# Last query group's rotary buffers moved into retired weight space, its copies rescheduled, and three odd probability casts moved from ScalarE to VectorE

A Trainium2 kernel in raw Bass, reviewed for correctness before it was run.

## The reference

~~~python
import numpy as np
import jax
import jax.numpy as jnp
def _softmax(x, axis=-1):
    return jax.nn.softmax(x, axis=axis)
def _gelu(x):
    return jax.nn.gelu(x, approximate=True)
def _silu(x):
    return jax.nn.silu(x)
def _sigmoid(x):
    return jax.nn.sigmoid(x)
def _layernorm(x, axis=-1, eps=1e-05):
    m = jnp.mean(x, axis=axis, keepdims=True)
    v = jnp.var(x, axis=axis, keepdims=True)
    return (x - m) / jnp.sqrt(v + eps)
def _scatter_add(tgt, idx, src, axis=0):
    return tgt.at[idx].add(src)
def _segment_sum(src, seg, n):
    return jax.ops.segment_sum(src, seg, n)
kernel_name = 'mk_seq_postln_d1_jaxref_r8_73e5c8'
def setup_inputs(seed: int=0):
    np.random.seed(seed)
    _w = jnp.asarray
    def _L0_attn_setup():
        import jax, jax.numpy as jnp
        import numpy as np
        B, S, D = (1, 256, 256)
        KV_RANK, Q_RANK = (64, 192)
        H, HKV = (16, 16)
        DR, DN, DV = (64, 128, 128)
        THETA = 10000.0
        def _rope_tables(seq_len, dim):
            inv_freq = 1.0 / THETA ** (jnp.arange(0, dim, 2, dtype=jnp.float32) / dim)
            ang = jnp.arange(seq_len, dtype=jnp.float32)[:, None] * inv_freq[None, :]
            return (jnp.cos(ang), jnp.sin(ang))
        def _apply_rope(t, cos, sin):
            te, to = (t[..., 0::2], t[..., 1::2])
            c, s = (cos[None, :, None, :], sin[None, :, None, :])
            re = te * c - to * s
            ro = te * s + to * c
            return jnp.stack([re, ro], axis=-1).reshape(t.shape)
        key = jax.random.key(seed)
        ks = jax.random.split(key, 9)
        w = lambda k, i, o: jax.random.normal(k, (i, o), jnp.float32) * 0.02
        return {'x': jax.random.normal(ks[0], (B, S, D), jnp.float32), 'w_dkv': w(ks[1], D, KV_RANK), 'w_kr': w(ks[2], D, DR), 'w_uk': w(ks[3], KV_RANK, HKV * DN), 'w_uv': w(ks[4], KV_RANK, HKV * DV), 'w_dq': w(ks[5], D, Q_RANK), 'w_qr': w(ks[6], Q_RANK, H * DR), 'w_uq': w(ks[7], Q_RANK, H * DN), 'w_o': w(ks[8], H * DV, D)}
    _L0_attn_in = _L0_attn_setup()
    def _L0_ffn_setup():
        import jax, jax.numpy as jnp
        import numpy as np
        D_MODEL = 256
        HIDDEN = int(2 * D_MODEL * 4 / 3)
        def ternary_quant(w):
            s = jnp.mean(jnp.abs(w))
            q = jnp.clip(jnp.round(w / s), -1.0, 1.0) * s
            return w + jax.lax.stop_gradient(q - w)
        key = jax.random.key(seed)
        k0, k1, k2, k3 = jax.random.split(key, 4)
        x = jax.random.normal(k0, (4, 512, D_MODEL), dtype=jnp.float32)
        std_in = 1.0 / np.sqrt(D_MODEL)
        std_h = 1.0 / np.sqrt(HIDDEN)
        w1 = jax.random.uniform(k1, (HIDDEN, D_MODEL), jnp.float32, -std_in, std_in)
        w3 = jax.random.uniform(k2, (HIDDEN, D_MODEL), jnp.float32, -std_in, std_in)
        w2 = jax.random.uniform(k3, (D_MODEL, HIDDEN), jnp.float32, -std_h, std_h)
        return {'x': x, 'w1': w1, 'w3': w3, 'w2': w2}
    _L0_ffn_in = _L0_ffn_setup()
    _d = {'L0_attn_x': _L0_attn_in['x'], 'L0_attn_w_dkv': _L0_attn_in['w_dkv'], 'L0_attn_w_kr': _L0_attn_in['w_kr'], 'L0_attn_w_uk': _L0_attn_in['w_uk'], 'L0_attn_w_uv': _L0_attn_in['w_uv'], 'L0_attn_w_dq': _L0_attn_in['w_dq'], 'L0_attn_w_qr': _L0_attn_in['w_qr'], 'L0_attn_w_uq': _L0_attn_in['w_uq'], 'L0_attn_w_o': _L0_attn_in['w_o'], 'L0_ffn_w1': _L0_ffn_in['w1'], 'L0_ffn_w3': _L0_ffn_in['w3'], 'L0_ffn_w2': _L0_ffn_in['w2']}
    _x0 = _d['L0_attn_x']
    _d['L0_attn_x'] = jax.random.normal(jax.random.fold_in(jax.random.key(seed), 1), (2, 1024, 256), dtype=_x0.dtype)
    del _x0
    return _d
def reference(L0_attn_x, L0_attn_w_dkv, L0_attn_w_kr, L0_attn_w_uk, L0_attn_w_uv, L0_attn_w_dq, L0_attn_w_qr, L0_attn_w_uq, L0_attn_w_o, L0_ffn_w1, L0_ffn_w3, L0_ffn_w2):
    def _L0_attn_ref(x, w_dkv, w_kr, w_uk, w_uv, w_dq, w_qr, w_uq, w_o):
        import jax, jax.numpy as jnp
        import numpy as np
        B, S, D = (1, 256, 256)
        KV_RANK, Q_RANK = (64, 192)
        H, HKV = (16, 16)
        DR, DN, DV = (64, 128, 128)
        THETA = 10000.0
        def _rope_tables(seq_len, dim):
            inv_freq = 1.0 / THETA ** (jnp.arange(0, dim, 2, dtype=jnp.float32) / dim)
            ang = jnp.arange(seq_len, dtype=jnp.float32)[:, None] * inv_freq[None, :]
            return (jnp.cos(ang), jnp.sin(ang))
        def _apply_rope(t, cos, sin):
            te, to = (t[..., 0::2], t[..., 1::2])
            c, s = (cos[None, :, None, :], sin[None, :, None, :])
            re = te * c - to * s
            ro = te * s + to * c
            return jnp.stack([re, ro], axis=-1).reshape(t.shape)
        b, s, d = x.shape
        cos, sin = _rope_tables(s, DR)
        c_kv = x @ w_dkv
        c_q = x @ w_dq
        k_r = _apply_rope((x @ w_kr).reshape(b, s, 1, DR), cos, sin)
        k_r = jnp.broadcast_to(k_r, (b, s, HKV, DR))
        k_n = (c_kv @ w_uk).reshape(b, s, HKV, DN)
        k = jnp.concatenate([k_r, k_n], axis=-1)
        q_r = _apply_rope((c_q @ w_qr).reshape(b, s, H, DR), cos, sin)
        q_n = (c_q @ w_uq).reshape(b, s, H, DN)
        q = jnp.concatenate([q_r, q_n], axis=-1)
        v = (c_kv @ w_uv).reshape(b, s, HKV, DV)
        scale = 1.0 / jnp.sqrt(jnp.float32(DR + DN))
        scores = jnp.einsum('bqhd,bkhd->bhqk', q, k) * scale
        attn = jax.nn.softmax(scores, axis=-1)
        out = jnp.einsum('bhqk,bkhd->bqhd', attn, v)
        out = out.reshape(b, s, H * DV)
        return out @ w_o
    def _L0_ffn_ref(x, w1, w3, w2):
        import jax, jax.numpy as jnp
        import numpy as np
        D_MODEL = 256
        HIDDEN = int(2 * D_MODEL * 4 / 3)
        def ternary_quant(w):
            s = jnp.mean(jnp.abs(w))
            q = jnp.clip(jnp.round(w / s), -1.0, 1.0) * s
            return w + jax.lax.stop_gradient(q - w)
        w1q = ternary_quant(w1)
        w3q = ternary_quant(w3)
        w2q = ternary_quant(w2)
        h1 = jnp.einsum('bsd,hd->bsh', x, w1q)
        h3 = jnp.einsum('bsd,hd->bsh', x, w3q)
        g = jax.nn.silu(h1) * h3
        return jnp.einsum('bsh,dh->bsd', g, w2q)
    x = L0_attn_x
    x = _layernorm(x + _L0_attn_ref(x, L0_attn_w_dkv, L0_attn_w_kr, L0_attn_w_uk, L0_attn_w_uv, L0_attn_w_dq, L0_attn_w_qr, L0_attn_w_uq, L0_attn_w_o), axis=-1)
    x = _layernorm(x + _L0_ffn_ref(x, L0_ffn_w1, L0_ffn_w3, L0_ffn_w2), axis=-1)
    return x
_drawn_inputs = setup_inputs
def setup_inputs(seed=0):
    import zlib
    import numpy as np
    out = dict(_drawn_inputs(seed))
    spreads = {}
    factors = {'L0_attn_w_dkv': 8.0,
     'L0_attn_w_kr': 8.0,
     'L0_attn_w_uk': 8.0,
     'L0_attn_w_uv': 8.0,
     'L0_attn_w_dq': 8.0,
     'L0_attn_w_qr': 8.0,
     'L0_attn_w_uq': 8.0,
     'L0_attn_w_o': 8.0}
    for name, (base, spread) in spreads.items():
        noise = np.random.default_rng([zlib.crc32(name.encode()), seed]).standard_normal(out[name].shape)
        drawn = base * np.exp(spread * noise) if base else spread * noise
        out[name] = jnp.asarray(drawn.astype(out[name].dtype))
    for name, factor in factors.items():
        out[name] = (out[name] * factor).astype(out[name].dtype)
    return out
~~~

## The kernel before

This version passed the check below.

Parts that the change does not touch are left out, as marked.

~~~python
import math
from contextlib import ExitStack
import numpy as np
import concourse.bass as bass
from concourse import mybir
B, S, D = 2, 1024, 256
H, DR, DN, DV = 16, 64, 128, 128
KVR, QR = 64, 192
HID = 682
THETA = 10000.0
EPS = 1e-5
P = 128
QT = S // P
KT = S // P
KC = D // P
PAIRS = H // 2
HALF = S // 2
GROUPS = 4
HT = -(-HID // P)
LAST = HID - (HT - 1) * P
W = 3 * HT * D
PROB_UP_LOG = 14.0 * math.log(2.0)
TILES = 4 * 4
DEEP = 4
KP = 2
KD = KT - KP
LSTEPS = 12
WARM = 24
FULL = 2.0 ** 15
EXP0, PT0, PTL0, PV0, OUT0, ROW0, Y0, STORED0, READ0 = 3, DEEP, 1, 2, 1, 1, 2, 1, 1
def rope_tables():
    inv = np.float32(1.0) / np.float32(THETA) ** (np.arange(0, DR, 2, dtype=np.float32) / np.float32(DR))
    ang = np.arange(S, dtype=np.float32)[:, None] * inv[None, :].astype(np.float32)
    cos = np.cos(ang.astype(np.float64)).astype(np.float32).T
    sin = np.sin(ang.astype(np.float64)).astype(np.float32).T
    return np.ascontiguousarray(np.tile(cos, (4, 1))), np.ascontiguousarray(np.tile(sin, (4, 1)))
def build(nc, x, w_dkv, w_kr, w_uk, w_uv, w_dq, w_qr, w_uq, w_o, w1, w3, w2, cos, sin, out):
    F = mybir.dt.float32
    R = mybir.dt.float32r
    F16 = mybir.dt.float16
    I32 = mybir.dt.int32
    ALU = mybir.AluOpType
    ACT = mybir.ActivationFunctionType
    AX = mybir.AxisListType
    SCALE = 1.0 / math.sqrt(DR + DN)
# ... lines 46 to 48 left out
    ternary = nc.dram_tensor("ternary", [P, W], F, kind="Internal").ap()
    wq_low = nc.dram_tensor("wq_low", [P, H * 2 * P], F, kind="Internal").ap()
    wvo_low = nc.dram_tensor("wvo_low", [P, PAIRS * D], F, kind="Internal").ap()
    ctx = ExitStack()
    with ctx:
        def sem(name):
            return ctx.enter_context(nc.semaphore(name))
        def sb(stack, name, shape, dt):
            return stack.enter_context(nc.sbuf_tensor(name, shape, dt))
        base = -(-nc.sbuf_base // 64) * 64
        arena = sb(ctx, "arena", [P, (nc.sbuf_usable_end - base) // 4 - 32], F)
        top = [0]
        def lay(start, *tensors):
            made, at = [], start
            for name, shape, dt in tensors:
                made.append(nc.alloc_sbuf_tensor_at(name, shape, dt, offset=base + at))
                at += -(-math.prod(shape[1:]) * (2 if dt == F16 else 4) // 64) * 64
            top[0] = max(top[0], at)
            return made, at
        (ident, Wvo_hi, Wq_hi, Wq_lo), K_AT = lay(
            0, ("ident", [P, P], F), ("Wvo_hi", [P, PAIRS, D], R),
            ("Wq_hi", [P, H, 2, P], R), ("Wq_lo", [P, H, 2, P], R))
        (Wvo_lo, xr), AT = lay(
            K_AT - H * 2 * P * 4, ("Wvo_lo", [P, PAIRS, D], R), ("xr", [P, QT, D], F))
        assert AT <= K_AT
        (K_hi, K_lo, V_hi, V_lo, ones_b, bounds, halves, scales, small, den, rden, rden_wide, rden_row, stats, mv, ve_rstd), QO_AT = lay(
            K_AT, ("K_hi", [P, S], F16), ("K_lo", [P, S], F16),
            ("V_hi", [P, KT, KVR], F16), ("V_lo", [P, KT, KVR], F16),
            ("ones_b", [P, P], F), ("bounds", [P, 16], F), ("halves", [P, 16], F), ("scales", [P, 16], F),
            ("small", [P, 16], F), ("den", [P, 2, 2, 4], F), ("rden", [P, 2, 2, 4], F),
            ("rden_wide", [P, 4, 2, KVR], F),
            ("rden_row", [P, HALF], F),
            ("stats", [P, QT, 6], F), ("mv", [P, QT, 2], F), ("ve_rstd", [P, 2, QT], F))
        limits, sums = bounds[:, 0:8], bounds[:, 8:16]
# ... lines 83 to 99 left out
        PT_END = SHARED_AT + 2 * 2 * 2 * KD * HALF * 2
# ... lines 101 to 150 left out
        Sa = ctx.enter_context(nc.psum_tensor("Sa", [P, S], F))
        Sb = ctx.enter_context(nc.psum_tensor("Sb", [P, S], F))
        Ta = ctx.enter_context(nc.psum_tensor("Ta", [P, HALF], F))
        Tb = ctx.enter_context(nc.psum_tensor("Tb", [P, HALF], F))
        OO = ctx.enter_context(nc.psum_tensor("OO", [P, S], F))
        Oa, Ob = OO[:, 0:HALF], OO[:, HALF:S]
        SS, TS, OS = (Sa, Sb), (Ta, Tb), (Oa, Ob)
        S_BANKS, T_BANK, O_BANK, ROW_BANK = (Sa, Sb, OO), Ta, Tb, Sb[:, 0:HALF]
        ROW_SLOT = 7
# ... lines 160 to 163 left out
        SQ = (Sa[:, 0:HALF], Sa[:, HALF:S], Sb[:, 0:HALF], Sb[:, HALF:S])
        Y_BANKS = (SQ[2], SQ[3], Ta[:, :], Tb[:, :]) * 2
        X_BANKS = (Oa, Ob, SQ[0], SQ[1])
        FF = (SQ[2], SQ[3], Ta[:, :], Tb[:, :])
# ... lines 168 to 189 left out
        turned_out = (sem("even_out"), sem("odd_out"))
        lat_hi, lat_lo, lat_moved = sem("lat_hi"), sem("lat_lo"), sem("lat_moved")
        rope_hi, rope_lo = sem("rope_hi"), (sem("even_lo"), sem("odd_lo"))
        w_max, x_sq, x_max, x_row, x_top = sem("w_max"), sem("x_sq"), sem("x_max"), sem("x_row"), sem("x_top")
        lim_pow, w_sq = sem("lim_pow"), sem("w_sq")
        ones_ready, sums_ps, lim_step = sem("ones_ready"), sem("sums_ps"), sem("lim_step")
        row_max = sem("row_max")
        scores_ready, max_ready, exp_done = sem("scores_ready"), sem("max_ready"), sem("exp_done")
        pt_ps, pt_hi, pt_lo = sem("pt_ps"), sem("pt_hi"), sem("pt_lo")
        part_hi, part_lo = sem("part_hi"), sem("part_lo")
        part_in = tuple(sem(f"part_in{i}") for i in range(DEEP))
        wq_out, wq_in, wq_ready = sem("wq_out"), sem("wq_in"), sem("wq_ready")
        pv_done, rden_ready, row_ps, row_ready = sem("pv_done"), sem("rden_ready"), sem("row_ps"), sem("row_ready")
        wide_ready = sem("wide_ready")
        out_ready, out_hi, out_lo = sem("out_ready"), sem("out_hi"), sem("out_lo")
        wvo_in = sem("wvo_in")
        xr_in, tt_in = sem("xr_in"), sem("tt_in")
        att_ps, att_res, ln_step, ln_pow = sem("att_ps"), sem("att_res"), sem("ln_step"), sem("ln_pow")
        x1_ready, x1T_ps, x1T_hid, x1T_lod = sem("x1_ready"), sem("x1T_ps"), sem("x1T_hid"), sem("x1T_lod")
# ... lines 209 to 217 left out
        def _(sp):
# ... lines 219 to 246 left out
            for b in range(B):
# ... lines 248 to 268 left out
                    sp.wait_ge(att_res, (b - 1) * 48 + 24)
                    sp.dma_start(Wq_lo[:, :, :, :].rearrange("p h c m -> p (h c m)").bitcast(F), wq_low).then_inc(wq_in, 16)
                    sp.wait_ge(wq_in, 16)
                    sp.sem_inc(wq_ready, 1)
                sp.wait_ge(k_lat_hi, b + 1)
                sp.dma_start_transpose(V_hi[:, :, :], K_hi[64:128, :]).then_inc(v_in, 16)
                sp.wait_ge(k_lat_lo, b + 1)
                sp.dma_start_transpose(V_lo[:, :, :], K_lo[64:128, :]).then_inc(v_in, 16)
                def rotary_moves(g, j):
                    sp.wait_ge(rope_lo[j], b * GROUPS + g + 1)
                    for s in range(4):
                        sp.dma_start(Q_parts[32 * j:32 * j + 32, 4 * g + s, :, :],
                                     turned_parts[32 * s:32 * s + 32, j, :, :]).then_inc(turned_out[j], 16)
                for g in range(GROUPS):
                    if g == 3:
                        sp.wait_ge(y_stored, b + STORED0)
                    for i in range(2):
                        t = 4 * g + 2 * i
                        sp.wait_ge(lat_lo, b * 4 * GROUPS + 4 * g + 2 * i + 2)
                        sp.dma_start(Q_parts[64:128, t, :, :], Q_parts[0:64, t + 1, :, :]).then_inc(lat_moved, 16)
                    if g < GROUPS - 1:
                        sp.wait_ge(lat_moved, (b * 2 * GROUPS + 2 * g + 2) * 16)
                        for j in range(2):
                            rotary_moves(g, j)
                def pair_sp(p, first):
                    pair = p + b * PAIRS
                    for n in range(TILES):
                        if first and n == 0:
                            sp.wait_ge(q_ps, (b + 1) * 4 * GROUPS)
                            sp.wait_ge(rope_sum, (b + 1) * 2 * GROUPS)
                        if first and n in (3, 5):
                            sp.wait_ge(lat_moved, (b + 1) * 32 * GROUPS)
                            rotary_moves(GROUPS - 1, n // 2 - 1)
                        if first and n == 8:
                            sp.wait_ge(lat_moved, (b + 1) * 32 * GROUPS)
                            for j in range(2):
                                sp.wait_ge(turned_out[j], (b + 1) * 64 * GROUPS)
                        if n % 8 == 0:
                            hold(sp, pv_done, PV0 + pair * 2 + n // 8 - 1)
                        hold(sp, part_lo, DEEP + pair * TILES + n + 1)
                        sp.dma_start_transpose(PT_dma[:, 1 - n // 8, n // 4 % 2, :, n % 4 * P:n % 4 * P + P],
                                               P_parts[:, n % 4, :, :].rearrange("p c k -> p (c k)")
                                               ).then_inc(part_in[n % 4], 16)
                def prefetch(c):
                    part = slice(2 * c, 2 * c + 2)
                    sp.dma_start(Wvo_lo[:, part, :].rearrange("p j d -> p (j d)").bitcast(F),
                                 wvo_low[:, 2 * c * D:(2 * c + 2) * D]).then_inc(wvo_in, 16)
                    sp.dma_start(xr[:, part, :], x_v[b][:, part, :]).then_inc(xr_in, 16)
                pair_sp(0, True)
                sp.wait_ge(q_ps, (b + 1) * 4 * GROUPS)
                sp.wait_ge(wq_out, 16)
                sp.wait_ge(wvo_out, 16)
                for c, end in enumerate((2, 4, 6, PAIRS)):
                    prefetch(c)
                    with sp.Fori(max(1, end - 2), end) as p:
                        pair_sp(p, False)
                sp.wait_ge(ff_out, 16)
                sp.wait_ge(pt_ps, (b + 1) * TILES * PAIRS + PT0)
                sp.wait_ge(part_lo, (b + 1) * TILES * PAIRS + DEEP)
                for r in range(DEEP):
                    sp.wait_ge(part_in[r], 16 * (b + 1) * (TILES * PAIRS // DEEP))
                sp.dma_start(TT[:, :].bitcast(F), ternary).then_inc(tt_in, 16)
        @block.gpsimd
        def _(pool):
            nc.gpsimd.memset(ident[:, :], 0.0).then_inc(const_ready, 1)
            nc.gpsimd.memset(ones[:, :], 1.0).then_inc(const_ready, 1)
            nc.gpsimd.memset(minus_half[:, :], -0.5).then_inc(const_ready, 1)
            pool.wait_ge(const_ready, 3)
            nc.gpsimd.affine_select(out=ident[:, :], in_=ident[:, :], compare_op=ALU.not_equal, fill=1.0, base=0,
                                    pattern=[[-1, P]], channel_multiplier=1).then_inc(const_ready, 1)
            for i in range(2):
                nc.gpsimd.memset(w13[:, i, HT - 1, :], 0.0).then_inc(pad_ready, 1)
            nc.gpsimd.memset(w2n[:, :, HID:HT * P], 0.0).then_inc(pad_ready, 1)
            nc.gpsimd.memset(ones_b[:, :], 1.0).then_inc(ones_ready, 1)
            pool.sem_inc(y_stored, STORED0)
            pool.sem_inc(part_lo, DEEP)
            for j in range(2):
                for c in range(2):
                    pool.wait_ge(qr_hi, 2 * j + c + 1)
                    src = wqr[:, c, :].rearrange("p (g m two) -> p two g m", two=2, m=P)[:, j]
                    nc.gpsimd.tensor_tensor(Wq_lo[:, j::4, c, :], src, Wq_hi[:, j::4, c, :].bitcast(F),
                                            ALU.subtract).then_inc(qr_lo, 1)
            for b in range(B):
                def bound_roots(batch):
                    pool.wait_ge(lim_step, batch * LSTEPS + 5)
                    nc.gpsimd.tensor_tensor(pow_of, pow_in, minus_half[:, 0:2], ALU.pow).then_inc(lim_pow, 1)
                if b == 0:
                    bound_roots(0)
                pool.wait_ge(k_mul, b * 3 + 3)
                nc.gpsimd.tensor_tensor(kmul[0:64, :], kmul[0:64, :], kturn[0:64, :], ALU.add).then_inc(k_rot, 1)
                pool.wait_ge(k_rot_hi, b + 1)
                pool.wait_ge(k_rot, b + 1)
                nc.gpsimd.tensor_tensor(K_lo[0:64, :], kmul[0:64, :], K_hi[0:64, :], ALU.subtract).then_inc(k_rot_lo, 1)
                def rotary_parts_low(g, j):
                    if g >= 1:
                        pool.wait_ge(turned_out[j], b * 64 * GROUPS + 64 * g)
                    pool.wait_ge(rope_hi, b * 2 * GROUPS + 2 * g + j + 1)
                    nc.gpsimd.tensor_tensor(turned_parts[:, j, 1, :], turned[:, j, :], turned_parts[:, j, 0, :],
                                            ALU.subtract).then_inc(rope_lo[j], 1)
                for g in range(GROUPS):
                    for j, op in enumerate((ALU.subtract, ALU.add)):
                        pool.wait_ge(rope_mul, b * 4 * GROUPS + 4 * g + j + 3)
                        if g >= 1:
                            pool.wait_ge(rope_lo[j], b * GROUPS + g)
                        nc.gpsimd.tensor_tensor(turned[:, j, :], qmul[:, 2 * j, :], qmul[:, 2 * j + 1, :],
                                                op).then_inc(rope_sum, 1)
                    if g < GROUPS - 1:
                        rotary_parts_low(g, 0)
                    if g == GROUPS - 2:
                        rotary_parts_low(g, 1)
                def widen(group, h):
                    hold(pool, rden_ready, group + 1)
                    src = rden[:, h].rearrange("p a t -> p t a").unsqueeze(3).broadcast_to([P, 4, 2, KVR])
                    nc.gpsimd.tensor_scalar(rden_wide[:, :, :, :], src, 1.0, 1.0, ALU.mult,
                                            ALU.mult).then_inc(wide_ready, 1)
                def low_out(group, pair_row, h):
                    cols = slice(h * HALF, (h + 1) * HALF)
                    hold(pool, out_ready, OUT0 + group + 1)
                    nc.gpsimd.tensor_copy(O_parts[:, pair_row, cols], QO[:, pair_row + 1, cols]).then_inc(out_hi, 1)
                    hold(pool, out_hi, group + 1)
                    nc.gpsimd.tensor_tensor(O_parts[:, pair_row + 1, cols], QO[:, pair_row + 1, cols],
                                            O_parts[:, pair_row, cols].bitcast(F), ALU.subtract).then_inc(out_lo, 1)
                def low_probs(tile, n):
                    hold(pool, part_hi, tile + 1)
                    nc.gpsimd.tensor_tensor(P_parts[:, n % DEEP, 1, :], probs[n % DEEP][:, KP * P:S],
                                            P_parts[:, n % DEEP, 0, :], ALU.subtract).then_inc(part_lo, 1)
                def pair_pool(p, first):
                    pair = b * PAIRS + p
                    for n in range(TILES):
                        h = n // 8
                        low_probs(pair * TILES + n, n)
                        if n % 8 == 0 and not (first and h == 0):
                            widen(pair * 2 + h - 1, 1 - h)
                        if n % 8 == 2 and not first:
                            low_out(pair * 2 + h - 2, p * 2 - 2, h)
                pair_pool(0, True)
                with pool.Fori(1, PAIRS) as p:
                    pair_pool(p, False)
                widen(b * PAIRS * 2 + 2 * PAIRS - 1, 1)
                def power(rows, n):
                    pool.wait_ge(ln_step, b * 5 + n)
                    nc.gpsimd.tensor_tensor(rstd[:, rows], ve[:, rows], minus_half[:, 0:rows.stop - rows.start],
                                            ALU.pow).then_inc(ln_pow, 1)
# ... lines 412 to 414 left out
                def low_part(h, t):
                    pool.wait_ge(ghi_done, b * 2 * HT + HT * h + t + 1)
                    nc.gpsimd.tensor_tensor(g_lo[:, t, :], gate[:, t % 2, :], g_hi[:, t, :].bitcast(F),
                                            ALU.subtract).then_inc(glo_done, 1)
                def store(h, part=0):
                    pool.wait_ge(y_ready, b * 3 + Y0 + (1 if h == 0 else part + 2))
                    rows = slice(2 * part if h else 0, 2 * part + 2 if h else 4)
                    nc.gpsimd.dma_start(out_v[b][:, 4 * h + rows.start:4 * h + rows.stop, :], yo[h][:, rows, :]).then_inc(y_out, 16)
                for t in range(HT):
                    low_part(0, t)
# ... lines 425 to 435 left out
                store(1, 1)
                pool.wait_ge(y_out, b * 48 + 48)
                pool.sem_inc(y_stored, 1)
        @block.scalar
        def _(act_):
# ... lines 441 to 494 left out
            for b in range(B):
# ... lines 496 to 516 left out
                def latents_high(g, i):
                    act_.wait_ge(q_ps, b * 4 * GROUPS + 4 * g + 3 + i)
                    for n in range(2):
                        copy(Q_parts[:, 4 * g + 2 * i + 1, 0, n * HALF:(n + 1) * HALF],
                             (TS, OS)[i][n][:, :]).then_inc(lat_hi, 1)
                def rotary_parts_high(g, j):
                    act_.wait_ge(rope_sum, b * 2 * GROUPS + 2 * g + j + 1)
                    if g >= 1:
                        act_.wait_ge(turned_out[j], b * 64 * GROUPS + 64 * g)
                    copy(turned_parts[:, j, 0, :], turned[:, j, :]).then_inc(rope_hi, 1)
                def exponent(tile, n):
                    act_.wait_ge(max_ready, tile + 1)
                    act_.wait_ge(pt_ps, tile + 1)
                    act_.wait_ge(part_lo, tile + 1)
                    nc.scalar.activation(probs[n % DEEP], scores_bank(n)[:, :], ACT.Exp, bias=nmax[:, n % 4:n % 4 + 1],
                                         scale=score_down,
                                         accum_out=den[:, n // 8 % 2, n // 4 % 2, n % 4:n % 4 + 1]).then_inc(exp_done, 1)
                for g in range(GROUPS):
                    if g == 3:
# ... lines 536 to 544 left out
                    if g == GROUPS - 2:
                        nc.scalar.activation(exp_warm, cq_up, ACT.Exp, scale=0.0)
                def part_high(tile, n, reused):
                    act_.wait_ge(exp_done, EXP0 + tile + 1)
                    if reused is not None:
                        act_.wait_ge(part_in[n % DEEP], reused)
                    copy(P_parts[:, n % DEEP, 0, :], probs[n % DEEP][:, KP * P:S]).then_inc(part_hi, 1)
                def transposed_high(tile, n):
                    act_.wait_ge(pt_ps, PT0 + tile + 1)
                    dst = PT_hi[:, 1 - n // 8, n // 4 % 2, :, n % 4 // 2 * 2 * P:(n % 4 // 2 + 1) * 2 * P]
                    copy(dst.rearrange("p k (t q) -> p t k q", t=2),
                         T_BANK[:, :].rearrange("p (t k q) -> p t k q", t=2, k=KP)).then_inc(pt_hi, 1)
                def pair_act(p, first, last):
                    pair = b * PAIRS + p
                    t0 = pair * TILES
                    def cast(m):
                        part_high(t0 + m, m, None if first and m < DEEP else 16 * (t0 // DEEP + m // DEEP))
                    for n in range(0, TILES, 2):
                        ahead = not (last and n == TILES - 2)
                        before = not first and not (last and n > 0)
                        behind = first and n < TILES - 2 or last
                        if ahead:
                            exponent(t0 + n + 2, n + 2)
                            if before:
                                cast(n + 1)
                            cast(n + 2)
                            exponent(t0 + n + 3, n + 3)
                        transposed_high(t0 + n + 1, n + 1)
                        if ahead and behind:
                            cast(n + 3)
                part_high(b * PAIRS * TILES, 0, None)
                exponent(b * PAIRS * TILES + 1, 1)
                part_high(b * PAIRS * TILES + 1, 1, None)
                act_.wait_ge(rope_sum, b * 2 * GROUPS + 2 * GROUPS)
                pair_act(0, True, False)
                with act_.Fori(1, PAIRS - 1) as p:
                    pair_act(p, False, False)
                pair_act(PAIRS - 1, False, True)
                def x1_high(h):
# ... lines 584 to 618 left out
        def _(dve):
# ... lines 620 to 627 left out
            def product_low(j):
                dve.wait_ge(prod_hi, j + 1)
                tile = 4 * (j // 2) + 2 + j % 2
                nc.vector.tensor_tensor(Wq_lo[:, tile, :, :], SQ[j % 2][:, 0:256].rearrange("p (c m) -> p c m", c=2),
                                        Wq_hi[:, tile, :, :].bitcast(F), ALU.subtract).then_inc(prod_lo, 1)
                dve.wait_ge(wvo_hid, j + 1)
                nc.vector.tensor_tensor(Wvo_lo_s[:, j, :], OS[j % 2][:, 256:512], Wvo_hi[:, j, :].bitcast(F),
                                        ALU.subtract).then_inc(wvo_sb, 1)
            def ternary_scales():
                dve.wait_ge(ff_mean, 1)
# ... lines 638 to 712 left out
            for b in range(B):
# ... lines 714 to 729 left out
                nc.vector.scalar_tensor_tensor(cq_lo[:, :], Sb[:, :], cq_up, cq_hi[:, :].bitcast(F), ALU.mult,
                                               ALU.subtract).then_inc(cq_lod, 1)
                dve.wait_ge(cq_hid, b * 3 + 3)
                for n in range(2):
                    low = cq_s[64:128, n * HALF:(n + 1) * HALF]
                    nc.vector.scalar_tensor_tensor(low, TS[n][64:128, :], cq_up[64:128], low.bitcast(F), ALU.mult,
                                                   ALU.subtract).then_inc(cq_lod, 1)
                key_product(slice(32, 64), slice(0, 32), kturn, k_up, tsin)
                key_product(slice(0, 32), slice(32, 64), kturn, k_minus, tsin)
                dve.wait_ge(k_lat_hi, b + 1)
                nc.vector.scalar_tensor_tensor(K_lo[64:128, :], OO[64:128, :], k_up[64:128], K_hi[64:128, :], ALU.mult,
                                               ALU.subtract).then_inc(k_lat_lo, 1)
                def rotary_parts_low(g, j):
                    dve.wait_ge(rope_hi, b * 2 * GROUPS + 2 * g + j + 1)
                    if g >= 1:
                        dve.wait_ge(turned_out[j], b * 64 * GROUPS + 64 * g)
                    nc.vector.tensor_tensor(turned_parts[:, j, 1, :], turned[:, j, :], turned_parts[:, j, 0, :],
                                            ALU.subtract).then_inc(rope_lo[j], 1)
                def latents_low(g, i):
                    for n in range(2):
                        t, cols = 4 * g + 2 * i + 1, slice(n * HALF, (n + 1) * HALF)
                        dve.wait_ge(lat_hi, b * 4 * GROUPS + 4 * g + 2 * i + n + 1)
                        nc.vector.tensor_tensor(Q_parts[:, t, 1, cols], (TS, OS)[i][n][:, :], Q_parts[:, t, 0, cols],
                                                ALU.subtract).then_inc(lat_lo, 1)
                def rotate(g):
                    for j, (tile, table, dst) in enumerate(((0, tcos, 0), (0, tsin, 2), (1, tsin, 1), (1, tcos, 3))):
                        if tile == j // 2 and j % 2 == 0:
                            dve.wait_ge(q_ps, b * 4 * GROUPS + 4 * g + tile + 1)
                        if g >= 1:
                            dve.wait_ge(rope_sum, b * 2 * GROUPS + 2 * g - 1 + dst // 2)
                        nc.vector.tensor_tensor(qmul[:, dst, :], SS[tile][:, :], table[:, :],
                                                ALU.mult).then_inc(rope_mul, 1)
                def maximum(tile, n):
                    dve.wait_ge(scores_ready, tile + 1)
                    nc.vector.tensor_reduce(nmax[:, n % 4:n % 4 + 1], scores_bank(n)[:, :], AX.X, ALU.max,
                                            negate=True).then_inc(row_max, 1)
                    dve.wait_ge(row_max, tile + 1)
                    nc.vector.tensor_scalar(nmax[:, n % 4:n % 4 + 1], nmax[:, n % 4:n % 4 + 1], score_down, PROB_UP_LOG,
                                            ALU.mult, ALU.add).then_inc(max_ready, 1)
                for g in range(GROUPS):
                    rotate(g)
                    if g == GROUPS - 1:
                        maximum(b * PAIRS * TILES, 0)
                    latents_low(g, 0)
                    if 0 < g < GROUPS - 1:
                        rotary_parts_low(g - 1, 1)
                    latents_low(g, 1)
                def rotary_parts_high(g, j):
                    dve.wait_ge(rope_sum, b * 2 * GROUPS + 2 * g + j + 1)
                    dve.wait_ge(turned_out[j], b * 64 * GROUPS + 64 * g)
                    nc.vector.tensor_copy(turned_parts[:, j, 0, :], turned[:, j, :]).then_inc(rope_hi, 1)
                def transposed_low(tile2, n):
                    dve.wait_ge(pt_hi, tile2 + 1)
                    place = (slice(None), 1 - n // 8, n // 4 % 2, slice(None),
                             slice(n % 4 // 2 * 2 * P, (n % 4 // 2 + 1) * 2 * P))
                    nc.vector.tensor_tensor(PT_lo[place].rearrange("p k (t q) -> p t k q", t=2),
                                            T_BANK[:, :].rearrange("p (t k q) -> p t k q", t=2, k=KP),
                                            PT_hi[place].rearrange("p k (t q) -> p t k q", t=2),
                                            ALU.subtract).then_inc(pt_lo, 1)
                def reciprocal(group, h):
                    dve.wait_ge(exp_done, EXP0 + group * 8 + 8)
                    nc.vector.reciprocal(rden[:, h], den[:, h]).then_inc(rden_ready, 1)
                def row_out(group, bank):
                    dve.wait_ge(row_ps, group + 1)
                    dve.wait_ge(out_ready, group + 1)
                    nc.vector.tensor_copy(rden_row[:, :], bank).then_inc(row_ready, 1)
                def normalise(group, pair_row, h):
                    dve.wait_ge(pv_done, PV0 + group + 1)
                    dve.wait_ge(row_ready, ROW0 + group + 1)
                    nc.vector.scalar_tensor_tensor(QO[:, pair_row + 1, h * HALF:(h + 1) * HALF], O_BANK[:, :], value_down,
                                                   rden_row[:, :], ALU.mult, ALU.mult).then_inc(out_ready, 1)
                def pair_dve(p, first, last):
                    pair = b * PAIRS + p
                    t0 = pair * TILES
                    for n in range(0, TILES, 2):
                        h = n // 8
                        if n % 8 == 0:
                            if not first:
                                normalise(pair * 2 + h - 2, p * 2 - 2, h)
                        for m in (n + 3, n + 4):
                            if not (last and m >= TILES):
                                maximum(t0 + m, m)
                        if first and n in (0, 2):
                            rotary_parts_high(GROUPS - 1, n // 2)
                        transposed_low(pair * (TILES // 2) + n // 2, n + 1)
                        if first and n in (0, 2):
                            rotary_parts_low(GROUPS - 1, n // 2)
                        if n % 8 == 2 and not (first and n == 2):
                            row_out(pair * 2 + h - 1, ROW_BANK)
                        if n % 8 == 4:
                            reciprocal(pair * 2 + h, h)
                maximum(b * PAIRS * TILES + 1, 1)
                maximum(b * PAIRS * TILES + 2, 2)
                dve.wait_ge(k_rot_lo, b + 1)
                pair_dve(0, True, False)
                with dve.Fori(1, PAIRS - 1) as p:
# ... lines 826 to 843 left out
                def first_norm(h):
                    dve.wait_ge(ln_pow, b * 5 + h + 1)
                    for t in range(4 * h, 4 * h + 4):
                        nc.vector.tensor_scalar(tok(x1, t), tok(res, t), mv[:, t, 0:1], rstd[:, t:t + 1],
                                                ALU.subtract, ALU.mult).then_inc(x1_ready, 1)
                dve.wait_ge(xr_in, b * 64 + 64)
                for t in range(4):
# ... lines 851 to 854 left out
                def x1_low(h):
                    for c in range(KC):
                        dve.wait_ge(x1T_hid, b * 4 + 2 * h + c + 1)
                        nc.vector.tensor_tensor(x1T_lo[h][:, c, :], TS[c][:, :], x1T_hi[h][:, c, :].bitcast(F),
                                                ALU.subtract).then_inc(x1T_lod, 1)
                def gate_tile(h, t):
                    u = b * 2 * HT + HT * h + t
# ... lines 862 to 870 left out
                def result_rows_0(first_row):
                    for t in range(first_row, first_row + 2):
# ... lines 873 to 875 left out
                        statistics(t, n)
                def result_pair(t0, n):
                    for t in (t0, t0 + 1):
                        result_row(t)
# ... lines 880 to 930 left out
        def _(pe):
# ... lines 932 to 998 left out
            for b in range(B):
# ... lines 1000 to 1067 left out
                def values(group, h, k):
# ... lines 1069 to 1071 left out
                    if k == KP:
                        for r in range(DEEP):
                            pe.wait_ge(part_in[r], group * 32 + 32)
                    if k < KP:
                        high, low = PT_hi[:, 1 - h, :, k, :], PT_lo[:, 1 - h, :, k, :]
# ... lines 1077 to 1090 left out
                Q_BANKS = ((Sa[:, 0:HALF], Sa[:, HALF:S]), (Sb[:, 0:HALF], Sb[:, HALF:S]),
                           (Ta[:, :], Tb[:, :]), (Oa[:, :], Ob[:, :]))
                def query_terms(g, j, ks):
# ... lines 1094 to 1100 left out
                    if 4 in ks:
                        last.then_inc(q_ps, 1)
                pe.wait_ge(lim_step, b * LSTEPS + 1)
                pe.wait_ge(cq_hid, b * 3 + 1)
# ... lines 1105 to 1115 left out
                for g in range(1, GROUPS):
                    for j in range(4):
                        if j < 2:
                            pe.wait_ge(rope_mul, b * 4 * GROUPS + 4 * g - 2 + 2 * j)
                        else:
                            pe.wait_ge(lat_lo, b * 4 * GROUPS + 4 * g - 4 + 2 * (j - 1))
                        if g == GROUPS - 1 and j == 3:
                            pe.wait_ge(k_rot_lo, b + 1)
                            pe.wait_ge(lat_moved, b * 32 * GROUPS + 32)
                            for i in range(2):
                                pe.wait_ge(turned_out[i], b * 64 * GROUPS + 64)
                            pe.wait_ge(rope_mul, b * 4 * GROUPS + 4 * GROUPS - 2)
                            scores(b * PAIRS * TILES, 0, 0, b * PAIRS * 2)
                        query_terms(g, j, range(5))
                def pair_pe(p, first, last):
                    pair = b * PAIRS + p
                    t0 = pair * TILES
                    for n in range(0, TILES, 2):
                        if first and n == TILES - 2:
                            pe.wait_ge(lat_moved, b * 32 * GROUPS + 32 * GROUPS)
                            for i in range(2):
                                pe.wait_ge(turned_out[i], b * 64 * GROUPS + 64 * GROUPS)
                        ahead = not (last and n == TILES - 2)
                        def next_scores(m):
                            if not (last and m >= TILES):
                                scores(t0 + m, m % TILES, p + m // TILES, pair * 2 + m // 8)
                        next_scores(n + 3)
                        if n % 8 != 4:
# ... lines 1144 to 1151 left out
                        if not (first and n < 8):
                            if n % 8 == 2:
                                pe.wait_ge(exp_done, EXP0 + t0 + n + 3)
                                sums_to_rows(pair * 2 + n // 8 - 1, ROW_BANK)
                            for k in range(n % 8, n % 8 + 2):
# ... lines 1157 to 1161 left out
                scores(b * PAIRS * TILES + 1, 1, 0, b * PAIRS * 2)
                pe.wait_ge(lat_lo, b * 4 * GROUPS + 4 * GROUPS)
                scores(b * PAIRS * TILES + 2, 2, 0, b * PAIRS * 2)
                pair_pe(0, True, False)
# ... lines 1166 to 1169 left out
                def project_out(tiles, js):
                    h = tiles[0] // 4
                    pe.wait_ge(out_lo, b * 2 * PAIRS + (2 * PAIRS - 2 if js[0] == 0 else 2 * PAIRS - 1 + h))
                    for t in tiles:
                        if js[0] == 0:
                            if t < 4:
                                pe.wait_ge(exp_done, EXP0 + b * TILES * PAIRS + TILES * PAIRS)
                            else:
                                pe.wait_ge(att_res, b * 48 + 3 * (t - 4) + 1)
# ... lines 1179 to 1271 left out
_INS = ['L0_attn_x', 'L0_attn_w_dkv', 'L0_attn_w_kr', 'L0_attn_w_uk', 'L0_attn_w_uv', 'L0_attn_w_dq',
        'L0_attn_w_qr', 'L0_attn_w_uq', 'L0_attn_w_o', 'L0_ffn_w1', 'L0_ffn_w3', 'L0_ffn_w2']
def kernel(**inputs):
# ... lines 1275 to 1280 left out
    for name, a in given:
        a = np.ascontiguousarray(a)
        arrays[name] = a
        args.append(nc.dram_tensor(name, a.shape, mybir.dt.from_np(a.dtype), kind="ExternalInput").ap())
    args.append(nc.dram_tensor("out_dram", (B, S, D), mybir.dt.float32, kind="ExternalOutput").ap())
# ... lines 1286 to 1289 left out
~~~

## The change

The rotated queries of the last group get buffers of their own, `turned_end` and `parts_end`, in the 16 KiB that `Wq_lo` occupies until the query products are finished. Their split and their moves into `Q_parts` can then run late in the first head pair, off its crowded start. Because `turned_parts` now serves only the first three groups, the transposes into `PT_dma` need to wait only for those. VectorE also takes the high-part casts of tiles 3, 5 and 7 of the first pair from ScalarE, counted on a new semaphore `odd_hi`.

~~~diff
--- before.py
+++ after.py
@@ -21,8 +21,9 @@
 W = 3 * HT * D
 PROB_UP_LOG = 14.0 * math.log(2.0)
 TILES = 4 * 4
 DEEP = 4
+ODD = (3, 5, 7)
 KP = 2
 KD = KT - KP
 LSTEPS = 12
 WARM = 24
@@ -69,8 +70,11 @@
             0, ("ident", [P, P], F), ("Wvo_hi", [P, PAIRS, D], R),
             ("Wq_hi", [P, H, 2, P], R), ("Wq_lo", [P, H, 2, P], R))
         (Wvo_lo, xr), AT = lay(
             K_AT - H * 2 * P * 4, ("Wvo_lo", [P, PAIRS, D], R), ("xr", [P, QT, D], F))
+        assert AT <= K_AT
+        (turned_end, parts_end), AT = lay(
+            K_AT - H * 2 * P * 4, ("turned_end", [P, 2, S], F), ("parts_end", [P, 2, 2, S], F16))
         assert AT <= K_AT
         (K_hi, K_lo, V_hi, V_lo, ones_b, bounds, halves, scales, small, den, rden, rden_wide, rden_row, stats, mv, ve_rstd), QO_AT = lay(
             K_AT, ("K_hi", [P, S], F16), ("K_lo", [P, S], F16),
             ("V_hi", [P, KT, KVR], F16), ("V_lo", [P, KT, KVR], F16),
@@ -195,9 +199,9 @@
         ones_ready, sums_ps, lim_step = sem("ones_ready"), sem("sums_ps"), sem("lim_step")
         row_max = sem("row_max")
         scores_ready, max_ready, exp_done = sem("scores_ready"), sem("max_ready"), sem("exp_done")
         pt_ps, pt_hi, pt_lo = sem("pt_ps"), sem("pt_hi"), sem("pt_lo")
-        part_hi, part_lo = sem("part_hi"), sem("part_lo")
+        part_hi, part_lo, odd_hi = sem("part_hi"), sem("part_lo"), sem("odd_hi")
         part_in = tuple(sem(f"part_in{i}") for i in range(DEEP))
         wq_out, wq_in, wq_ready = sem("wq_out"), sem("wq_in"), sem("wq_ready")
         pv_done, rden_ready, row_ps, row_ready = sem("pv_done"), sem("rden_ready"), sem("row_ps"), sem("row_ready")
         wide_ready = sem("wide_ready")
@@ -274,19 +278,21 @@
                 sp.dma_start_transpose(V_hi[:, :, :], K_hi[64:128, :]).then_inc(v_in, 16)
                 sp.wait_ge(k_lat_lo, b + 1)
                 sp.dma_start_transpose(V_lo[:, :, :], K_lo[64:128, :]).then_inc(v_in, 16)
                 def rotary_moves(g, j):
+                    parts = parts_end if g == GROUPS - 1 else turned_parts
                     sp.wait_ge(rope_lo[j], b * GROUPS + g + 1)
                     for s in range(4):
                         sp.dma_start(Q_parts[32 * j:32 * j + 32, 4 * g + s, :, :],
-                                     turned_parts[32 * s:32 * s + 32, j, :, :]).then_inc(turned_out[j], 16)
+                                     parts[32 * s:32 * s + 32, j, :, :]).then_inc(turned_out[j], 16)
                 for g in range(GROUPS):
                     if g == 3:
                         sp.wait_ge(y_stored, b + STORED0)
                     for i in range(2):
                         t = 4 * g + 2 * i
-                        sp.wait_ge(lat_lo, b * 4 * GROUPS + 4 * g + 2 * i + 2)
-                        sp.dma_start(Q_parts[64:128, t, :, :], Q_parts[0:64, t + 1, :, :]).then_inc(lat_moved, 16)
+                        if g < GROUPS - 1:
+                            sp.wait_ge(lat_lo, b * 4 * GROUPS + 4 * g + 2 * i + 2)
+                            sp.dma_start(Q_parts[64:128, t, :, :], Q_parts[0:64, t + 1, :, :]).then_inc(lat_moved, 16)
                     if g < GROUPS - 1:
                         sp.wait_ge(lat_moved, (b * 2 * GROUPS + 2 * g + 2) * 16)
                         for j in range(2):
                             rotary_moves(g, j)
@@ -295,15 +301,18 @@
                     for n in range(TILES):
                         if first and n == 0:
                             sp.wait_ge(q_ps, (b + 1) * 4 * GROUPS)
                             sp.wait_ge(rope_sum, (b + 1) * 2 * GROUPS)
-                        if first and n in (3, 5):
+                        if first and n == 8:
+                            for j in range(2):
+                                sp.wait_ge(turned_out[j], (b + 1) * 64 * GROUPS - 64)
+                        if first and n in (9, 10):
+                            t = 4 * (GROUPS - 1) + 2 * (n - 9)
+                            sp.wait_ge(lat_lo, (b + 1) * 4 * GROUPS)
+                            sp.dma_start(Q_parts[64:128, t, :, :], Q_parts[0:64, t + 1, :, :]).then_inc(lat_moved, 16)
+                        if first and n in (13, 15):
                             sp.wait_ge(lat_moved, (b + 1) * 32 * GROUPS)
-                            rotary_moves(GROUPS - 1, n // 2 - 1)
-                        if first and n == 8:
-                            sp.wait_ge(lat_moved, (b + 1) * 32 * GROUPS)
-                            for j in range(2):
-                                sp.wait_ge(turned_out[j], (b + 1) * 64 * GROUPS)
+                            rotary_moves(GROUPS - 1, n // 2 - 6)
                         if n % 8 == 0:
                             hold(sp, pv_done, PV0 + pair * 2 + n // 8 - 1)
                         hold(sp, part_lo, DEEP + pair * TILES + n + 1)
                         sp.dma_start_transpose(PT_dma[:, 1 - n // 8, n // 4 % 2, :, n % 4 * P:n % 4 * P + P],
@@ -317,8 +326,10 @@
                 pair_sp(0, True)
                 sp.wait_ge(q_ps, (b + 1) * 4 * GROUPS)
                 sp.wait_ge(wq_out, 16)
                 sp.wait_ge(wvo_out, 16)
+                for j in range(2):
+                    sp.wait_ge(turned_out[j], (b + 1) * 64 * GROUPS)
                 for c, end in enumerate((2, 4, 6, PAIRS)):
                     prefetch(c)
                     with sp.Fori(max(1, end - 2), end) as p:
                         pair_sp(p, False)
@@ -367,11 +378,13 @@
                                             ALU.subtract).then_inc(rope_lo[j], 1)
                 for g in range(GROUPS):
                     for j, op in enumerate((ALU.subtract, ALU.add)):
                         pool.wait_ge(rope_mul, b * 4 * GROUPS + 4 * g + j + 3)
-                        if g >= 1:
+                        if g == GROUPS - 1:
+                            pool.wait_ge(q_ps, (b + 1) * 4 * GROUPS)
+                        elif g >= 1:
                             pool.wait_ge(rope_lo[j], b * GROUPS + g)
-                        nc.gpsimd.tensor_tensor(turned[:, j, :], qmul[:, 2 * j, :], qmul[:, 2 * j + 1, :],
+                        nc.gpsimd.tensor_tensor((turned_end if g == GROUPS - 1 else turned)[:, j, :], qmul[:, 2 * j, :], qmul[:, 2 * j + 1, :],
                                                 op).then_inc(rope_sum, 1)
                     if g < GROUPS - 1:
                         rotary_parts_low(g, 0)
                     if g == GROUPS - 2:
@@ -387,17 +400,19 @@
                     nc.gpsimd.tensor_copy(O_parts[:, pair_row, cols], QO[:, pair_row + 1, cols]).then_inc(out_hi, 1)
                     hold(pool, out_hi, group + 1)
                     nc.gpsimd.tensor_tensor(O_parts[:, pair_row + 1, cols], QO[:, pair_row + 1, cols],
                                             O_parts[:, pair_row, cols].bitcast(F), ALU.subtract).then_inc(out_lo, 1)
-                def low_probs(tile, n):
+                def low_probs(tile, n, odd=False):
                     hold(pool, part_hi, tile + 1)
+                    if odd:
+                        pool.wait_ge(odd_hi, b * len(ODD) + ODD.index(n) + 1)
                     nc.gpsimd.tensor_tensor(P_parts[:, n % DEEP, 1, :], probs[n % DEEP][:, KP * P:S],
                                             P_parts[:, n % DEEP, 0, :], ALU.subtract).then_inc(part_lo, 1)
                 def pair_pool(p, first):
                     pair = b * PAIRS + p
                     for n in range(TILES):
                         h = n // 8
-                        low_probs(pair * TILES + n, n)
+                        low_probs(pair * TILES + n, n, first and n in ODD)
                         if n % 8 == 0 and not (first and h == 0):
                             widen(pair * 2 + h - 1, 1 - h)
                         if n % 8 == 2 and not first:
                             low_out(pair * 2 + h - 2, p * 2 - 2, h)
@@ -570,9 +585,12 @@
                             cast(n + 2)
                             exponent(t0 + n + 3, n + 3)
                         transposed_high(t0 + n + 1, n + 1)
                         if ahead and behind:
-                            cast(n + 3)
+                            if first and n + 3 in ODD:
+                                act_.sem_inc(part_hi, 1)
+                            else:
+                                cast(n + 3)
                 part_high(b * PAIRS * TILES, 0, None)
                 exponent(b * PAIRS * TILES + 1, 1)
                 part_high(b * PAIRS * TILES + 1, 1, None)
                 act_.wait_ge(rope_sum, b * 2 * GROUPS + 2 * GROUPS)
@@ -775,18 +793,26 @@
                         rotary_parts_low(g - 1, 1)
                     latents_low(g, 1)
                 def rotary_parts_high(g, j):
                     dve.wait_ge(rope_sum, b * 2 * GROUPS + 2 * g + j + 1)
-                    dve.wait_ge(turned_out[j], b * 64 * GROUPS + 64 * g)
-                    nc.vector.tensor_copy(turned_parts[:, j, 0, :], turned[:, j, :]).then_inc(rope_hi, 1)
+                    nc.vector.tensor_copy(parts_end[:, j, 0, :], turned_end[:, j, :]).then_inc(rope_hi, 1)
+                def last_parts_low(j):
+                    dve.wait_ge(rope_hi, (b + 1) * 2 * GROUPS - 1 + j)
+                    nc.vector.tensor_tensor(parts_end[:, j, 1, :], turned_end[:, j, :], parts_end[:, j, 0, :],
+                                            ALU.subtract).then_inc(rope_lo[j], 1)
                 def transposed_low(tile2, n):
                     dve.wait_ge(pt_hi, tile2 + 1)
                     place = (slice(None), 1 - n // 8, n // 4 % 2, slice(None),
                              slice(n % 4 // 2 * 2 * P, (n % 4 // 2 + 1) * 2 * P))
                     nc.vector.tensor_tensor(PT_lo[place].rearrange("p k (t q) -> p t k q", t=2),
                                             T_BANK[:, :].rearrange("p (t k q) -> p t k q", t=2, k=KP),
                                             PT_hi[place].rearrange("p k (t q) -> p t k q", t=2),
                                             ALU.subtract).then_inc(pt_lo, 1)
+                def odd_high(tile, n):
+                    dve.wait_ge(exp_done, EXP0 + tile + 1)
+                    if n >= DEEP:
+                        dve.wait_ge(part_in[n % DEEP], 16 * (tile // DEEP))
+                    nc.vector.tensor_copy(P_parts[:, n % DEEP, 0, :], probs[n % DEEP][:, KP * P:S]).then_inc(odd_hi, 1)
                 def reciprocal(group, h):
                     dve.wait_ge(exp_done, EXP0 + group * 8 + 8)
                     nc.vector.reciprocal(rden[:, h], den[:, h]).then_inc(rden_ready, 1)
                 def row_out(group, bank):
@@ -808,13 +834,15 @@
                                 normalise(pair * 2 + h - 2, p * 2 - 2, h)
                         for m in (n + 3, n + 4):
                             if not (last and m >= TILES):
                                 maximum(t0 + m, m)
-                        if first and n in (0, 2):
-                            rotary_parts_high(GROUPS - 1, n // 2)
+                        if first and n in (8, 12):
+                            rotary_parts_high(GROUPS - 1, n // 4 - 2)
                         transposed_low(pair * (TILES // 2) + n // 2, n + 1)
-                        if first and n in (0, 2):
-                            rotary_parts_low(GROUPS - 1, n // 2)
+                        if first and n in (8, 12):
+                            last_parts_low(n // 4 - 2)
+                        if first and n + 3 in ODD:
+                            odd_high(t0 + n + 3, n + 3)
                         if n % 8 == 2 and not (first and n == 2):
                             row_out(pair * 2 + h - 1, ROW_BANK)
                         if n % 8 == 4:
                             reciprocal(pair * 2 + h, h)
@@ -1130,9 +1158,9 @@
                 def pair_pe(p, first, last):
                     pair = b * PAIRS + p
                     t0 = pair * TILES
                     for n in range(0, TILES, 2):
-                        if first and n == TILES - 2:
+                        if not (first or last) and n == TILES - 2:
                             pe.wait_ge(lat_moved, b * 32 * GROUPS + 32 * GROUPS)
                             for i in range(2):
                                 pe.wait_ge(turned_out[i], b * 64 * GROUPS + 64 * GROUPS)
                         ahead = not (last and n == TILES - 2)
~~~

## The check

The check is the build for the chip, then a run in the instruction-level simulator with its race detector on. The run must end, and the outputs must be finite and agree with the reference within bounds. The ways it can end:

A. it passes
B. a data race: two accesses to the same memory (SBUF, PSUM or DRAM) that nothing orders, a PSUM bank conflict among them
C. a semaphore race: a wait that different increments can meet, or an increment or clear that is not ordered with a wait and can change what the wait sees
D. deadlock or hang: instructions wait on each other for ever, whether the build finds the cycle, the simulator stops, or the run times out
E. NaN or inf turns up in an output or on the way
F. wrong values: finite, but they differ from the reference by more than the check allows
G. a read of memory that was never written or still holds another tile's data, or an access out of bounds
H. the build refuses the kernel: no space, an operand or instruction that the hardware rules do not allow, or a check of the builder such as low-precision accumulation
I. the chip stops the program with an error

## The review, before the run

**Aliased space, highest risk.** `turned_end` (2·1024·4 = 8192 bytes) and `parts_end` (2·2·1024·2 = 8192 bytes) start at `K_AT - H * 2 * P * 4`. They fill exactly the 16384 bytes of `Wq_lo`, which later hold `Wvo_lo` and `xr`. Users of those bytes include:
- PE reads of `Wq_lo`. Pool now has `pool.wait_ge(q_ps, (b + 1) * 4 * GROUPS)`, so all 16 query products are finished. Safe.
- Prefetch of `Wvo_lo` and `xr`. SP first waits `turned_out[j]` at `(b + 1) * 64 * GROUPS`. That covers the reads of `parts_end` and, through `rope_lo`, of `turned_end`. Safe.
- The reload of `Wq_lo` in batch 1. It is ordered by `att_res`, then `wq_ready` and `q_ps`. This looks safe.
- The save of `Wq_lo` to the DRAM tensor `wq_low` in batch 0, a 2 MiB DMA that signals `wq_out`. The only visible wait for it is SP's `sp.wait_ge(wq_out, 16)`, after `pair_sp(0, True)`. That was early enough while prefetch was the first overwriter.

Pool is now the first overwriter. It writes `turned_end` before any first-pair transpose and has no wait on `wq_out`. VectorE's writes of `parts_end` inherit Pool's order.

`q_ps` proves that PE has read `Wq_lo`. PE's waits on `turned_out` and `lat_moved` concern later DMAs from SP. The Trainium skill's DMA page says completion is not FIFO per issuing engine. In simulated time the save is probably long over, but a happens-before detector needs an edge between a DMA read and a Pool write of the same bytes. A `wq_out` wait in an omitted line could close this.

**`part_hi` increments.** For tiles 3, 5 and 7, ScalarE runs `act_.sem_inc(part_hi, 1)` without a wait. The preceding even cast increments `part_hi` on completion. The skill's PSUM page says a sequencer increment can fire before earlier engine work completes.

Pool's wait for tile n+2 could then be met by the bare increment. The waits in `exponent(n+3)` and `transposed_high(n+1)` do not cover `cast(n+2)`. This is the second doubt, harmless if the simulator orders the increment behind that engine's work. Tiles 3, 5 and 7 themselves are covered by `odd_hi` at 3b+1, 3b+2 and 3b+3.

**`P_parts` and `probs`.** For n = 5 and 7, `odd_high` waits `16 * (tile // DEEP)`, i.e. 16·(32b+1), which is the slot's previous DMA. For n = 3 there is no earlier tile in the batch. `exponent` waits `part_lo`, and Pool passes it only after `odd_hi`, so `probs` is not overwritten early. Safe.

**Rotary counts.** `last_parts_low` waits `rope_hi` at 8b+7 and 8b+8, equal to the old values. `rope_lo[j]` reaches 4b+4. SP at n = 13 and 15 picks j = 0 and 1; VectorE produces them at n = 8 and 12. `lat_moved` moves t = 12 and 14 at n = 9 and 10. Counts agree.

**PE's later wait.** Group 3 feeds pairs 6 and 7, and the wait at n = 14 first runs in pair 1. Pair 2 may be scored at n = 12 of pair 1, before that wait. However, `values` at n = 2 of pair 1 waits `part_in` ≥ 64 (batch 0). Those transposes were issued after SP waited `turned_out` for groups 0 to 2. Ordered.

**Transposes at n = 8.** `turned_parts` now serves only groups 0 to 2, so the bound `(b + 1) * 64 * GROUPS - 64` suffices.

**Deadlock.** The last `q_ps` does not need group 3's `rope_sum`. `odd_high(7)` needs tile 3's DMA, which needs `odd_hi` from an earlier VectorE step. SP at n = 15 waits on VectorE at n = 12, which does not need tile 15's DMA. No cycle found.

**Numerics, shapes, space.** The cast to fp16 changes engine only; slices match and the layout ends at `K_AT`.

Least trusted: Pool's group-3 write of `turned_end`, guarded by `q_ps`.

A 0.27, B 0.52, C 0.12, D 0.03, E 0.01, F 0.02, G 0.01, H 0.01, I 0.01

Forecast: B.

## The result

The version failed with a semaphore race.

~~~text
SemaphoreRace: Pool (I-1268) waits for semaphore $181 part_hi >= 3, which can be met by Activation (I-2028) (incremented it to 3) and also by Activation (I-2035) (incremented it to 4): on hardware the wait may pass after either.
~~~

## The repair

A later version passed the same check. Against the failing version:

~~~diff
--- before.py
+++ after.py
@@ -396,21 +396,23 @@
                                             ALU.mult).then_inc(wide_ready, 1)
                 def low_out(group, pair_row, h):
                     cols = slice(h * HALF, (h + 1) * HALF)
                     hold(pool, out_ready, OUT0 + group + 1)
                     nc.gpsimd.tensor_copy(O_parts[:, pair_row, cols], QO[:, pair_row + 1, cols]).then_inc(out_hi, 1)
                     hold(pool, out_hi, group + 1)
                     nc.gpsimd.tensor_tensor(O_parts[:, pair_row + 1, cols], QO[:, pair_row + 1, cols],
                                             O_parts[:, pair_row, cols].bitcast(F), ALU.subtract).then_inc(out_lo, 1)
                 def low_probs(tile, n, odd=False):
-                    hold(pool, part_hi, tile + 1)
                     if odd:
                         pool.wait_ge(odd_hi, b * len(ODD) + ODD.index(n) + 1)
+                        pool.sem_inc(part_hi, 1)
+                    else:
+                        hold(pool, part_hi, tile + 1)
                     nc.gpsimd.tensor_tensor(P_parts[:, n % DEEP, 1, :], probs[n % DEEP][:, KP * P:S],
                                             P_parts[:, n % DEEP, 0, :], ALU.subtract).then_inc(part_lo, 1)
                 def pair_pool(p, first):
                     pair = b * PAIRS + p
                     for n in range(TILES):
                         h = n // 8
                         low_probs(pair * TILES + n, n, first and n in ODD)
                         if n % 8 == 0 and not (first and h == 0):
                             widen(pair * 2 + h - 1, 1 - h)
@@ -580,21 +582,19 @@
                         behind = first and n < TILES - 2 or last
                         if ahead:
                             exponent(t0 + n + 2, n + 2)
                             if before:
                                 cast(n + 1)
                             cast(n + 2)
                             exponent(t0 + n + 3, n + 3)
                         transposed_high(t0 + n + 1, n + 1)
                         if ahead and behind:
-                            if first and n + 3 in ODD:
-                                act_.sem_inc(part_hi, 1)
-                            else:
+                            if not (first and n + 3 in ODD):
                                 cast(n + 3)
                 part_high(b * PAIRS * TILES, 0, None)
                 exponent(b * PAIRS * TILES + 1, 1)
                 part_high(b * PAIRS * TILES + 1, 1, None)
                 act_.wait_ge(rope_sum, b * 2 * GROUPS + 2 * GROUPS)
                 pair_act(0, True, False)
                 with act_.Fori(1, PAIRS - 1) as p:
                     pair_act(p, False, False)
                 pair_act(PAIRS - 1, False, True)
~~~

## Which parts matter

Each of these was run through the same check:

- only the part of the repair at lines 405 to 408 (from `hold(pool, part_hi, tile + 1)`) of the failing version: failed with a semaphore race, as before
- only the part of the repair at lines 589 to 591 (from `if first and n + 3 in ODD:`) of the failing version: deadlocked ("DeadlockException: Deadlock detected! / simulate(): machine quiescent with 8 timeline(s) still parked — deadlock: /   core 0 I-1310: parked on SemWait { wait: SyncWait { sync_type: semaphore, id: 181, ant_name: Some("part_hi"), wait_mode: sem_ge_imm, wait_value: Some(15), wait_reg: None }, receive_overhead_ns: 8 }")

## Why

**The fault.** In the first pair of each batch, ScalarE no longer casts tiles 3, 5 and 7. To keep `part_hi` in step it runs a bare `act_.sem_inc(part_hi, 1)` in the place of each cast. That increment belongs to no engine instruction, so nothing ties it to the completion of the even cast before it, which also raises `part_hi`.

**The count, batch 0.** ScalarE's increments of `part_hi`, in code order:

- `part_high(b * PAIRS * TILES, 0, None)` gives 1.
- `part_high(b * PAIRS * TILES + 1, 1, None)` gives 2.
- At `n = 0` of `pair_act(0, True, False)`, `cast(n + 2)` casts tile 2 and gives 3. This matches I-2028.
- After `exponent` of tile 3 and `transposed_high` of tile 1, the bare increment for tile 3 gives 4. This matches I-2035.

Pool waits for tile 2 with `hold(pool, part_hi, tile + 1)`, that is for 3. If the bare increment lands while the cast is in flight, the count is 2 + 1 = 3. Pool then passes and reads `P_parts[:, n % DEEP, 0, :]` before the cast has finished writing it.

`exponent` of tile 3 does not close the gap. Its `part_lo` wait is for 4, already met by `pool.sem_inc(part_lo, DEEP)`. The bare increments for tiles 5 and 7 have the same shape, against Pool's waits for tiles 4 and 6 (5 and 7). The message names only the first.

**The repair.** It has two halves.

- ScalarE's bare increment is removed. From then on ScalarE raises `part_hi` only on completion of casts, in engine order.
- For tiles 3, 5 and 7 of the first pair Pool waits `odd_hi` and raises `part_hi` itself, in place of `hold`. Later thresholds of `tile + 1` therefore still hold. Pool's increment precedes its next `part_hi` wait in Pool's own program order. The wait for tile 4, say, needs 5, which is Pool's own increment for tile 3 plus the completed casts of tiles 0, 1, 2 and 4.

This is a cure. Tiles 3, 5 and 7 of the first pair are gated by the completion of VectorE's cast and the other tiles by the completion of ScalarE's cast.

**The partial runs.** Both halves are needed.

- With Pool's half alone, ScalarE's loose increment is still there, and the run failed with a semaphore race.
- With ScalarE's half alone, three increments are missing while Pool still waits for `tile + 1`. After the casts through tile m ≥ 8, `part_hi` stands at m + 1 − 3.

The reported wait for 15 is Pool's for tile 14 of the first pair, so it needs the cast of tile 17. In `pair_act` for pair 0 that cast is skipped at `n = 14`, because `behind` is false there. It comes in pair 1 at `n = 0`, as `cast(n + 1)`, after `exponent(t0 + n + 2, n + 2)` of tile 18. That `exponent` waits for `part_lo` at 19, which is 4 primed plus Pool's tiles 0 to 14. Pool waits for ScalarE's later cast while ScalarE waits for Pool's tile 14. That the wait is Pool's, and the ScalarE side, are derived from the code; the message names only the `part_hi` wait for 15.

**What had no part.** The repair leaves `turned_end`, `parts_end`, the rescheduled copies and the moved PE wait as they were, and that version passed. The evidence does not show which line orders the save through `wq_out` against Pool's write of `turned_end`.

## On a chip

It could do harm: the Trainium skill's page "PSUM — Partial Sum Buffer" says a sequencer-only increment can fire once earlier work is dispatched, before it completes. Pool could then subtract an unfinished or stale high part and leave a wrong low part in `P_parts`. Whether the timing ever opens that window is not shown.

## The review in hindsight

The review named the cause and chose another letter. Its `part_hi` paragraph says that "Pool's wait for tile n+2 could then be met by the bare increment" and that the waits in between "do not cover `cast(n+2)`". That is the reported race with n = 0.

The step that went wrong is "harmless if the simulator orders the increment behind that engine's work". This set aside the rule the review had just cited, on an assumption it did not check. It also stopped short of the count: two completed casts plus one loose increment already make 3, Pool's threshold for tile 2. All of those lines are visible.

C received 0.12 and B 0.52. The forecast of B rested on a missing `wq_out` order, which the review itself said an omitted line might supply. The repaired version leaves that write as it was and passed.

Its other checks on `odd_hi`, `rope_lo`, `turned_out` and the absence of a cycle agree with the repaired version passing.

## What to carry to other kernels

When work moves to another engine and the old engine raises the semaphore bare to keep the count, ask whether an earlier instruction there still owes an increment to the same semaphore. If it does, add the loose increment to the count without that one and compare the sum with every wait. Raising it in the waiting engine's own program order, after a wait on the real producer, kept the thresholds and passed here. Removing the increment without changing the waits deadlocked.
